# A change to a kernel

A Trainium2 kernel in Tile for eight cores. Each change is traced through the code before it is run; then its result is given, and at the end why.

## The inputs

From the reference program:

~~~python
kernel_name = 'mk_seq_preln_d1_jaxref_r8_88239e'
~~~

The reference program's inputs, by name, type and shape, before any split over the cores:

~~~text
L0_attn_x: bfloat16 [4, 1024, 128]
L0_attn_Wq: bfloat16 [128, 128]
L0_attn_bq: bfloat16 [128]
L0_attn_Wk: bfloat16 [128, 128]
L0_attn_bk: bfloat16 [128]
L0_attn_Wv: bfloat16 [128, 128]
L0_attn_bv: bfloat16 [128]
L0_attn_Wo: bfloat16 [128, 128]
L0_attn_bo: bfloat16 [128]
L0_ffn_ew: bfloat16 [6, 3]
L0_ffn_act_w: bfloat16 [6]
L0_ffn_We: bfloat16 [20, 128, 128]
L0_ffn_be: bfloat16 [20, 128]
L0_ffn_Wq: bfloat16 [6, 128, 128]
L0_ffn_Wk: bfloat16 [6, 128, 128]
L0_ffn_Wv: bfloat16 [6, 128, 128]
L0_ffn_Wo: bfloat16 [6, 128, 128]
L0_ffn_ln_g: bfloat16 [128]
L0_ffn_ln_b: bfloat16 [128]
~~~

## The kernel

This version passes the check below. Parts that the changes do not touch are left out, as marked.

~~~python
from contextlib import ExitStack
import concourse.bass as bass
from concourse import mybir
from concourse.masks import make_identity
F32 = mybir.dt.float32
BF = mybir.dt.bfloat16
AF = mybir.ActivationFunctionType
ALU = mybir.AluOpType
AX = mybir.AxisListType
N_NODE = 6
EQ, EK, EV, IK, IV = [], [], [], [], []
_l = 0
for _c in range(N_NODE):
    _n = min(_c + 1, 5)
    EQ.append(_l + _n - 1)
    EK.append(_l)
    EV.append(_l + _n // 2)
    IK.append(_c - _n)
    IV.append(_c - _n + _n // 2)
    _l += _n
R_BQ, R_BV, R_BO, R_G, R_B = 20, 21, 22, 23, 24
NVEC = 25
N_PT = 6
SHIFT = 40.0 * 8 ** 0.5
BOUND2 = (100.0 ** 2 * 8) / 1.03
class Ring:
    def __init__(self, n):
        self.n, self.hist = n, []
class Slot:
    def __init__(self, ring):
        self.ring, self.freed = ring, None
class Op:
    __slots__ = ("t", "eng", "dur", "fn", "alloc", "free", "mode", "wait", "deps", "succ", "left", "ready", "i", "st", "lane", "alt")
SWITCH, ISSUE = 110, 60
TUNE = dict(E=7.4, EJ=1.1, PV=16.0, PJ=3.7, KV=9.0, VV=10.9, SL=150, MP=2, LP=0, ER=1, FM=3.3, QM=31.9, NO=-6.6, CT=9.4, Q=23.5, OUT=-11.7, SK=1, U=17.0, E0=11.0, EP=0.0, XV=2.3, XA=18.3)
LAT = {"P": 190, "A": 190, "V": 150, "G": 150}
SAME = {"P": 0, "A": 60, "V": 120, "G": 100}
class Plan:
    def __init__(self):
        self.ops, self.writer, self.readers = [], {}, {}
    def op(self, t, eng, dur, fn, r=(), w=(), alloc=(), free=(), mode=None, wait=0, lane=None):
        o = Op()
        o.lane = lane
        o.t, o.eng, o.dur, o.fn, o.alloc, o.free, o.mode, o.wait = t, eng, dur, fn, alloc, free, mode, wait
        o.alt = dict(zip("AV", dur)) if eng == "X" else None
        o.deps, o.succ, o.ready, o.i = set(), [], 0.0, len(self.ops)
        for k in r:
            if k in self.writer:
                o.deps.add(self.writer[k])
            self.readers.setdefault(k, []).append(o)
        for k in w:
            if k in self.writer:
                o.deps.add(self.writer[k])
            o.deps.update(self.readers.pop(k, ()))
            self.writer[k] = o
        o.deps.discard(o)
        self.ops.append(o)
        return o
    def order(self):
        free = {"P": 0.0, "A": 0.0, "V": 0.0, "G": 0.0}
        mode, lanes = None, [0.0, 0.0]
# ... lines 62 to 70 left out
        while len(out) < len(self.ops):
            best = None
            for e, cs in cand.items():
# ... lines 74 to 90 left out
                m = min(x[0] for x in lst)
                def key(x):
                    p = x[1]
                    t = p.t
                    if p.alt:
                        t += TUNE["XV"] if e == "V" else TUNE["XA"]
                    if e == "P":
                        if p.mode != mode:
                            t += TUNE["MP"]
                        elif p.lane is not None and lanes[p.lane] >= lanes[1 - p.lane]:
                            t += TUNE["LP"]
                    return (t, p.i)
# ... lines 103 to 131 left out
            for n in o.succ:
                n.left -= 1
                lat = SAME[o.eng] if n.eng == o.eng else LAT[o.eng]
                n.ready = max(n.ready, end + lat + n.wait)
                if not n.left:
                    for x in "AV" if n.alt else n.eng:
# ... lines 138 to 142 left out
def input_shard_spec():
    return {"L0_attn_x": (("core_a", "core_b"), None, None)}
def kernel(tc, ins, outs):
# ... lines 146 to 151 left out
    with ExitStack() as es:
        const = es.enter_context(tc.sbuf_pool(name="const", bufs=1))
        wk = es.enter_context(tc.sbuf_pool(name="wk", bufs=2))
        ptp = es.enter_context(tc.sbuf_pool(name="ptp", bufs=N_PT))
        psB = es.enter_context(tc.psum_pool(name="psB", bufs=3))
# ... lines 157 to 159 left out
        for key in ("x", 0, 1, 2, "f"):
            for h in range(2):
                rx[key, h] = const.tile([128, 8, 256], BF, name=f"rx{key}_{h}")
# ... lines 163 to 171 left out
        xo = const.tile([128, 4, 128], BF, name="xo")
        xt = const.tile([128, 4, 128], BF, name="xt")
# ... lines 174 to 177 left out
        w0 = const.tile([128, 4, 128], BF, name="w0")
        for i, n in enumerate(("Wq", "Wk", "Wv", "Wo")):
            (nc.scalar, nc.sync)[i % 2].dma_start(out=w0[:, i, :], in_=ins["L0_attn_" + n][:, :])
        vec = const.tile([NVEC, 128], BF, name="vec")
# ... lines 182 to 190 left out
        sc = const.tile([1, 24], BF, name="sc")
        nc.sync.dma_start(out=sc[:, 0:18], in_=ins["L0_ffn_ew"][:, :].flatten().unsqueeze(0))
        nc.sync.dma_start(out=sc[:, 18:24], in_=ins["L0_ffn_act_w"][:].unsqueeze(0))
        We = const.tile([128, 20, 128], BF, name="We")
        nc.sync.dma_start(out=We[:], in_=ins["L0_ffn_We"][:, :, :].rearrange("e i o -> i e o"))
        WF = {}
        for n in ("Wq", "Wk", "Wv", "Wo"):
            WF[n] = const.tile([128, 6, 128], BF, name="F" + n)
# ... lines 199 to 209 left out
        def evac(o, i, bias=None, eng="a"):
            if eng == "v":
                if bias is None:
                    nc.vector.tensor_copy(o, i)
                else:
                    nc.vector.tensor_scalar(o, i, bias, None, op0=ALU.add)
            elif bias is None:
                nc.scalar.activation(o, i, AF.Copy)
            else:
                nc.scalar.activation(o, i, AF.Identity, bias=bias)
        ident = const.tile([128, 128], BF, name="ident")
        make_identity(nc, ident[:])
        mhalf = const.tile([128, 8], F32, name="mhalf")
        nc.gpsimd.memset(mhalf[:], -0.5)
        ones = const.tile([1, 128], BF, name="ones")
# ... lines 225 to 227 left out
        WQ0 = const.tile([128, 16, 32], BF, name="WQ0")
        WK0 = const.tile([128, 16, 32], BF, name="WK0")
        IQ0 = const.tile([128, 16, 32], BF, name="IQ0")
        WVO0 = const.tile([128, 2, 128], BF, name="WVO0")
# ... lines 232 to 235 left out
        def norm_stats(src_list, eps, n):
            mv = wk.tile([128, n, 2], F32, name="mv", tag=f"mv{n}")
            for i, s in enumerate(src_list):
                st = wk.tile([128, 6], F32, name="st", tag="st", bufs=4)
                nc.vector.bn_stats(st[:], s)
                nc.vector.bn_aggr(mv[:, i, :], st[:])
            ve = wk.tile([128, n], F32, name="ve", tag=f"ve{n}")
            nc.gpsimd.tensor_scalar(ve[:], mv[:, :, 1], eps, None, op0=ALU.add)
            rs = wk.tile([128, n], F32, name="rs", tag=f"rs{n}")
            nc.gpsimd.tensor_tensor(rs[:], ve[:], mhalf[:, 0:n], op=ALU.pow)
            return mv, rs
        def pmt(shape, dt=F32):
            return psM.tile(shape, dt, name="pm")
# ... lines 249 to 257 left out
        hT = [const.tile([128, 512], BF, name=f"hT{s}") for s in range(2)]
        sts = [norm_stats([src[:, t, :] for t in range(4)], 1e-5, 4) for src in (xo, xt)]
        kone[8] = const.tile([128, 1], F32, name="kone8")
        nc.vector.tensor_reduce(out=kone[8][:], in_=idv[:, :, 8:9], axis=AX.XY, op=ALU.add)
        mean_w = const.tile([128, 1], BF, name="mean_w")
        nc.vector.memset(mean_w[:], -1.0 / 1024)
        nhm = const.tile([128, 1], F32, name="nhm")
        hTc = [const.tile([128, 512], BF, name=f"hTc{s}") for s in range(2)]
        pmean = psA.tile([128, 1], F32, name="acc")
        pts = []
        for s, src in ((0, xo), (1, xt)):
            mv, rs = sts[s]
            hb = wk.tile([128, 4, 128], BF, name="hb")
            pt = psB.tile([128, 512], BF, name="B")
            pts.append(pt)
            for t in range(4):
                nc.vector.tensor_scalar(
                    hb[:, t, :], src[:, t, :], mv[:, t, 0:1], rs[:, t : t + 1], op0=ALU.subtract, op1=ALU.mult
                )
                nc.tensor.transpose(pt[:, t * 128 : (t + 1) * 128], hb[:, t, :], ident[:])
                nc.tensor.matmul(pmean[:], hb[:, t, :], mean_w[:], start=(s + t == 0), stop=(s == 1 and t == 3))
            evac(hT[s][:], pt[:])
        evac(nhm[:], pmean[:], eng="v")
        for s in range(2):
            evac(hTc[s][:], pts[s][:], bias=nhm[:], eng="v")
        vT = const.tile([128, NVEC], BF, name="vT")
        bQ0 = const.tile([128, 4], F32, name="bQ0")
        bQB = const.tile([128, 4], F32, name="bQB")
        nkone = const.tile([128, 1], F32, name="nkone")
        scb = const.tile([128, 24], F32, name="scb")
        bcs = const.tile([128, 3, 128], F32, name="bcs")
        xb = const.tile([128, 4, 128], F32, name="xb")
        pv = psA.tile([128, NVEC + 1], BF, name="acc")
        nc.tensor.transpose(pv[:, 0:NVEC], vec[:], ident[0:NVEC, 0:NVEC])
        evac(vT[:], pv[:, 0:NVEC], eng="v")
        pb = psA.tile([128, 32], F32, name="acc")
# ... lines 294 to 303 left out
        def op(*a, **k):
            return plan.op(*a, **k)
        RB, RACC, RPM, RPT = Ring(3), Ring(2), Ring(1), Ring(N_PT)
        accb = psA.tile([128, 2, 256], F32, name="acc")
        n_acc = [0]
        def pm_op(t, pe_dur, build, r, w, evacs, ring=None):
            sl = Slot(ring or RPM)
            box = {}
            def pe():
                box["p"] = build()
            p = op(t, "P", pe_dur, pe, r=r, w=[sl], alloc=[sl], mode=128)
            es_ = []
            for i, (eng, dur, fn, r2, w2) in enumerate(evacs):
                e = op(
                    t,
                    eng,
                    dur,
                    (lambda e, fn=fn: fn(box["p"], e)) if eng == "X" else (lambda fn=fn: fn(box["p"])),
                    r=[sl] + list(r2),
                    w=w2,
                    free=[sl] if i == len(evacs) - 1 else [],
                )
                es_.append(e)
                p.deps |= e.deps
            p.deps -= set(es_)
            p.deps.discard(p)
            return box
        def xdur(n, bias):
            return (50 + 0.834 * n + (93 if bias else 0), 66 + 1.042 * n + (60 if bias else 0))
        def ev(n, o, bias, w, r=()):
            return ("X", xdur(n, bias), lambda p, e: evac(o(), p, bias=bias() if bias else None, eng=e), r, w)
        def make_k(t, KT, kn, g, s, WK, src, dk, r):
            def build():
                pk = pmt([128, 512])
                nc.tensor.matmul(pk[:], WK()[:, g * 128 : (g + 1) * 128], src(), start=True, stop=True)
                return pk[:]
# ... lines 340 to 347 left out
        def make_v(t, V, vn, s, H, dk, WV, src, r):
            def build():
                pk = pmt([128, 4, H, dk])
                for t in range(4):
                    nc.tensor.matmul(
                        pk[:, t, :, :].rearrange("p h d -> p (h d)"),
                        src()[:, t * 128 : (t + 1) * 128],
                        WV(),
                        start=True,
                        stop=True,
                    )
                return pk[:]
            pm_op(t, 430, build, r, [], [ev(512, lambda: V[:, 4 * s : 4 * s + 4, :, 0:dk], None, [("V", vn, s)])])
        class Unit:
            def __init__(self, name, dk, G, scale, WQ, bQ, src, KT, kn, V, vn):
                self.name, self.dk, self.G, self.scale = name, dk, G, scale
                self.WQ, self.bQ, self.src = WQ, bQ, src
                self.KT, self.kn, self.V, self.vn = KT, kn, V, vn
                self.QT, self.QM, self.m2 = {}, {}, {}
                self.PT, self.acc = {}, {}
                self.ctx = None
            def q(self, t, gs, r):
                def build():
                    pq = pmt([128, len(gs), 256])
                    for i, g in enumerate(gs):
                        nc.tensor.matmul(
                            pq[:, i, :], self.WQ()[:, g * 128 : (g + 1) * 128], self.src(), start=True, stop=True
                        )
                    return pq
                def out(p, i, g, eng):
                    self.QT[g] = wk.tile([128, 256], BF, name="QT", tag="QT", bufs=10)
                    evac(self.QT[g][:], p[:, i, :], bias=self.bQ()[:, g : g + 1], eng=eng)
                pm_op(
                    t,
                    215 * len(gs),
                    build,
                    r,
                    [],
                    [
                        ("X", xdur(256, 1), lambda p, e, i=i, g=g: out(p, i, g, e), (), [("QT", self.name, g)])
                        for i, g in enumerate(gs)
                    ],
                )
            def s_step(self, t, g, qt, pr, kh):
                dk, nm = self.dk, self.name
                sl = Slot(RB)
                box = {}
                def pe():
                    if g not in self.m2:
                        self.m2[g] = wk.tile([128, 2, 2, 2, 2], F32, name="m2", tag="m2", bufs=6)
                    S = box["S"] = psB.tile([128, 2, 512], F32, name="B")
                    for jj in range(2):
                        j = 2 * pr + jj
                        nc.tensor.matmul(
                            S[:, jj, :],
                            self.QT[g][32 * j : 32 * j + 32, qt * 128 : (qt + 1) * 128],
                            self.KT[32 * j : 32 * j + 32, g, kh * 512 : (kh + 1) * 512],
                            start=True,
                            stop=True,
                            tile_position=(32 * j, 0),
                        )
                op(t, "P", 430, pe, r=[("QT", nm, g), ("K", self.kn, g, kh)], w=[sl], alloc=[sl], mode=32, lane=pr)
                op(
                    t,
                    "V",
                    1131,
                    lambda: nc.vector.reduce_max(self.m2[g][:, kh, qt, pr, :], box["S"][:], axis=AX.X),
                    r=[sl],
                    w=[("m2", nm, g, qt, pr, kh)],
                    free=[sl],
                )
            def fin_max(self, t, g, qt):
                dk, nm = self.dk, self.name
                def f():
                    nc.vector.tensor_reduce(
                        out=mx[dk, g % 2][:, qt, :, dk],
                        in_=self.m2[g][:, :, qt, :, :].rearrange("p k a b -> p (a b) k"),
                        axis=AX.X,
                        op=ALU.max,
                        negate=True,
                    )
                op(
                    t,
                    "V",
                    80,
                    f,
                    r=[("m2", nm, g, qt, b, c) for b in range(2) for c in range(2)],
                    w=[("M", dk, g % 2, qt)],
                )
            def qm(self, t, g, qt, r):
                qs = slice(qt * 128, (qt + 1) * 128)
                def build():
                    M = mx[self.dk, g % 2]
                    pq = pmt([128, 128])
                    nc.tensor.matmul(
                        pq[:], self.WQ()[:, g * 128 : (g + 1) * 128], self.src()[:, qs], start=True, stop=False
                    )
                    nc.tensor.matmul(
                        pq[:], M[:, qt, :, :].rearrange("p j r -> p (j r)"), ident[:], start=False, stop=True
                    )
                    return pq
                def out(p, e):
                    if g not in self.QM:
                        self.QM[g] = wk.tile([128, 256], BF, name="QM", bufs=4)
                    evac(self.QM[g][:, qs], p[:], bias=self.bQ()[:, g : g + 1], eng=e)
# ... lines 453 to 460 left out
            def e_step(self, t, g, qt, pr, kq):
# ... lines 462 to 470 left out
                def pe():
                    if first:
                        self.PT[g, pr].tile = ptp.tile([128, 2, 8, 256], BF, name="PT")
                    ST = box["S"] = psB.tile([128, 2, 512], F32, name="B")
                    for kk in range(4):
                        for jj in range(2):
                            j = 2 * pr + jj
                            kt = 4 * kq + kk
                            nc.tensor.matmul(
                                ST[:, jj, kk * 128 : (kk + 1) * 128],
                                self.KT[32 * j : 32 * j + 32, g, kt * 128 : (kt + 1) * 128],
                                self.QM[g][32 * j : 32 * j + 32, qs],
                                start=True,
                                stop=True,
                                tile_position=(32 * j, 0),
                            )
                def act():
                    nc.scalar.activation(
                        self.PT[g, pr].tile[:, :, 4 * kq : 4 * kq + 4, qs],
                        box["S"][:].rearrange("p j (k q) -> p j k q", k=4),
                        AF.Exp,
                        scale=self.scale,
                    )
# ... lines 494 to 504 left out
                op(t, "A", 904, act, r=[sl], w=[("PT", nm, g, pr, qt, kq)], free=[sl])
            def pv(self, t, g, pr, qt, jj):
                nm = self.name
                first = (pr, qt, jj) == (TUNE["ER"], 0, 0)
                alloc = []
                if first:
                    self.acc[g] = Slot(RACC)
                    alloc = [self.acc[g]]
                def pe():
                    if first:
                        o = accb[:, n_acc[0] % 2, 0 : 8 * (self.dk + 1)]
                        n_acc[0] += 1
                        self.acc[g].tile = o.rearrange("p (a j d) -> p a j d", a=2, j=4)
                    j = 2 * pr + jj
                    for kt in range(8):
                        nc.tensor.matmul(
                            self.acc[g].tile[:, qt, j, :],
                            self.PT[g, pr].tile[:, jj, kt, qt * 128 : (qt + 1) * 128],
                            self.V[:, kt, 4 * g + j, :],
                            start=(kt == 0),
                            stop=(kt == 7),
                        )
# ... lines 527 to 540 left out
            def norm(self, t, g):
                dk, nm = self.dk, self.name
                box = {}
                def f1():
                    acc = self.acc[g].tile
                    rc = box["rc"] = wk.tile([128, 2, 4, 1], F32, name="rc", bufs=4)
                    nc.vector.reciprocal(rc[:], acc[:, :, :, dk : dk + 1])
                def f2():
                    acc = self.acc[g].tile
                    if self.ctx is None:
                        self.ctx = wk.tile([128, 2, 4 * self.G, dk], BF, name="ctx", tag="ctx", bufs=3)
                    nc.vector.tensor_tensor(
                        out=self.ctx[:, :, 4 * g : 4 * g + 4, :],
                        in0=acc[:, :, :, 0:dk],
                        in1=box["rc"][:].to_broadcast([128, 2, 4, dk]),
                        op=ALU.mult,
                    )
# ... lines 558 to 560 left out
            def make_cT(self, t):
                def build():
                    pc = pmt([128, 256], BF)
                    for qt in range(2):
                        nc.tensor.transpose(
                            pc[:, qt * 128 : (qt + 1) * 128],
                            self.ctx[:, qt, :, :].rearrange("p h d -> p (h d)"),
                            ident[:],
                        )
                    return pc
                def out(p, e):
                    self.cT = wk.tile([128, 256], BF, name="cT", bufs=4)
                    evac(self.cT[:], p[:], eng=e)
                pm_op(
                    t,
                    200,
                    build,
                    [("ctx", self.name, g) for g in range(self.G)],
                    [],
                    [("X", xdur(256, 0), out, (), [("cT", self.name)])],
                )
            def attention(self, T0, qr, bounded=False):
                T = TUNE
                for g in range(self.G):
                    t0 = T0 + 8 * g
                    for qt in range(2):
                        for i in range(4):
                            pr, kh = (i % 2, i // 2) if T["SK"] else divmod(i, 2)
                            if not bounded:
                                self.s_step(t0 + 4 * qt + i, g, qt, pr, kh)
                        if not bounded:
                            self.fin_max(t0 - T["FM"], g, qt)
                            self.qm(t0 - T["QM"], g, qt, qr)
                        for i in range(4):
                            pr, kq = divmod(i, 2)
                            if T["SK"]:
                                pr, kq = kq, pr
                            if T["ER"]:
                                pr = 1 - pr
                            e0 = T["E0"] if bounded else T["E"]
                            self.e_step(t0 + 4 * qt + e0 + T["EJ"] * i, g, qt, pr, kq)
                        for pr in (1, 0) if T["ER"] else (0, 1):
                            for jj in range(2):
                                self.pv(
                                    t0 + 4 * qt + T["PV"] + T["PJ"] * (1 - pr if T["ER"] else pr) + jj / 2, g, pr, qt, jj
                                )
                    self.norm(t0 - T["NO"], g)
                self.make_cT(T0 - T["CT"])
        KT0 = const.tile([128, 4, 1024], BF, name="KT0")
        V0 = const.tile([128, 8, 16, 9], BF, name="V0")
        x1 = const.tile([128, 4, 128], F32, name="x1")
        x1b = const.tile([128, 4, 128], F32, name="x1b")
        nT = {}
        for c in range(-1, 5):
            w = 2 if c <= 2 else 1
            nT[c] = [const.tile([128, w, 256], BF, name=f"n{c+1}_{h}") for h in range(2)]
        def nsrc(c, h):
            return nT[c][h][:].rearrange("p a q -> p (a q)")
        def send(t, key, h, src, r):
            op(
                t,
                "G",
                400,
                lambda: cc.remote_dma_broadcast_einops(
                    rx[key, h][:], src(), remote_sem=sem[key, h], repeat="R p f -> S p R f"
                ),
                r=r,
                w=[("sent", key, h)],
            )
        def receive(t, key, h, dst):
            def f():
                cc.wait_inc(sem[key, h], 16, acquire=[rx[key, h][:]])
                nc.gpsimd.tensor_copy(dst(), rx[key, h][:, bass.ds(partner, 1), :].rearrange("p r f -> p (r f)"))
            op(t, "G", 500, f, r=[("sent", key, h)], w=[("nT", key, h, 1)], wait=4500)
        def bias_rows_pe():
            pbo = pmt([128, 3, 128])
# ... lines 637 to 648 left out
        def xb_add():
            nc.gpsimd.tensor_tensor(xb[:], bcs[:, 0:1, :].to_broadcast([128, 4, 128]), xo[:], op=ALU.add)
        for i in range(2):
            mx[8, i] = const.tile([128, 2, 4, 32], BF, name=f"mx8_{i}")
            nc.gpsimd.memset(mx[8, i][:], 0.0)
        nc.gpsimd.memset(V0[:, :, :, 8:9], 1.0)
        for i in range(2):
            mx[16, i] = const.tile([128, 2, 4, 32], BF, name=f"mx16_{i}")
            nc.gpsimd.memset(mx[16, i][:], 0.0)
        kone[16] = const.tile([128, 1], F32, name="kone16")
# ... lines 659 to 675 left out
        for u in U0:
            for g in range(4):
                u.QM[g] = const.tile([128, 256], BF, name=f"Q0_{u.name[1]}_{g}")
        def q0(t, h):
            u = U0[h]
            def build():
                pq = psB.tile([128, 2, 512], F32, name="B")
                pq = pq[:].rearrange("p a (b q) -> p (a b) q", b=2)
                for g in range(4):
                    nc.tensor.matmul(
                        pq[:, g, :], WQ0f[:, g * 128 : (g + 1) * 128], u.src(), start=True, stop=True
                    )
                return pq
            def out(p, g, eng):
                evac(u.QM[g][:], p[:, g, :], bias=bQB[:, g : g + 1], eng=eng)
# ... lines 691 to 702 left out
        def k0(t, g):
            def build():
                pk = psB.tile([128, 2, 512], F32, name="B")
                for s in range(2):
                    nc.tensor.matmul(pk[:, s, :], WK0f[:, g * 128 : (g + 1) * 128], hTc[s][:], start=True, stop=True)
                return pk[:].rearrange("p s k -> p (s k)")
# ... lines 709 to 717 left out
        def v0(t):
            def build():
                pv = psB.tile([128, 2, 512], F32, name="B")
                pv = pv[:].rearrange("p s (t h d) -> p (s t) h d", t=4, d=8)
                for t in range(8):
                    nc.tensor.matmul(
                        pv[:, t, :, :].rearrange("p h d -> p (h d)"),
                        hT[t // 4][:, (t % 4) * 128 : (t % 4 + 1) * 128],
                        WVO0[:, 0, :],
                        start=True,
                        stop=True,
                    )
                return pv
            pm_op(t, 500, build, [], [], [ev(1024, lambda: V0[:, :, :, 0:8], None, [("V", "L0", 0), ("V", "L0", 1)])], ring=RB)
        sq = const.tile([128, 12, 128], F32, name="sq")
        nrm = const.tile([128, 12, 16], F32, name="nrm")
        mqk = const.tile([128, 2], BF, name="mqk")
        mx2 = const.tile([1, 2], F32, name="mx2")
        prod = const.tile([1, 1], F32, name="prod")
        flag = const.tile([1, 1], mybir.dt.int32, name="flag")
        WQc, WKc = WQ0[:, :, 0:8], WK0[:, :, 0:8]
        def bound(t):
            for b, (src, Wc) in enumerate(((0, WQc), (0, WKc), (1, WKc))):
                sl = Slot(RB)
                box = {}
                def pe(src=src, Wc=Wc, b=b, box=box):
                    S = box["S"] = psB.tile([128, 2, 512], F32, name="B")
                    for i in range(4):
                        o = S[:, 0, i * 128 : (i + 1) * 128]
                        h_ = (hTc if b else hT)[src]
                        nc.tensor.matmul(o, h_[:, i * 128 : (i + 1) * 128], Wc, start=True, stop=(b > 0))
                        if b == 0:
                            nc.tensor.matmul(
                                o,
                                ident[0:NVEC, R_BQ : R_BQ + 1].to_broadcast([NVEC, 128]),
                                vec[:],
                                start=False,
                                stop=True,
                            )
                def square(b=b, box=box):
                    nc.scalar.activation(
                        sq[:, 4 * b : 4 * b + 4, :], box["S"][:, 0, :].rearrange("p (a c) -> p a c", a=4), AF.Square
                    )
                op(t, "P", 500, pe, w=[sl], alloc=[sl], mode=128)
                op(t, "A", 478, square, r=[sl], w=[("sq", b)], free=[sl])
                op(
                    t,
                    "V",
                    600,
                    lambda b=b: nc.vector.tensor_reduce(
                        out=nrm[:, 4 * b : 4 * b + 4, :].rearrange("p a h -> p (a h)"),
                        in_=sq[:, 4 * b : 4 * b + 4, :].rearrange("p a (h d) -> p (a h) d", d=8),
                        axis=AX.X,
                        op=ALU.add,
                    ),
                    r=[("sq", b)],
                    w=[("nrm", b)],
                )
            def mxs():
                for i, (lo, hi) in enumerate(((0, 4), (4, 12))):
                    nc.vector.reduce_max(mqk[:, i : i + 1], nrm[:, lo:hi, :].rearrange("p a h -> p (a h)"), axis=AX.X)
            op(t, "V", 330, mxs, r=[("nrm", b) for b in range(3)], w=["mqk"])
            def tr():
                p = pmt([1, 2, 128], BF)
                for i in range(2):
                    nc.tensor.transpose(p[:, i, :], mqk[:, i : i + 1], ident[:])
                return p
            def fin_(p):
                nc.vector.reduce_max(mx2[:], p[:], axis=AX.X)
                nc.vector.tensor_tensor(out=prod[:], in0=mx2[:, 0:1], in1=mx2[:, 1:2], op=ALU.mult)
                nc.vector.tensor_scalar(flag[:], prod[:], BOUND2, None, op0=ALU.is_gt)
            pm_op(t, 100, tr, ["mqk"], [], [("V", 700, fin_, (), ["flag"])])
        def true_max():
            for h in range(2):
                for g in range(4):
                    u = U0[h]
                    m2 = wk.tile([128, 2, 2, 2, 2], F32, name="m2", tag="m2", bufs=6)
                    for qt in range(2):
                        for pr in range(2):
                            for kh in range(2):
                                S = psB.tile([128, 2, 512], F32, name="B")
# ... lines 799 to 809 left out
                    M = mx[8, g % 2]
# ... lines 811 to 827 left out
        def stats_ops(t, u, srcs, eps, r, w):
            def f1():
                u.mv = wk.tile([128, 2, 2], F32, name="mv", tag="mvu", bufs=3)
                u.bst = wk.tile([128, 2, 6], F32, name="bst", bufs=3)
                for i, s in enumerate(srcs()):
                    nc.vector.bn_stats(u.bst[:, i, :], s)
            def f2():
                for i in range(2):
                    nc.vector.bn_aggr(u.mv[:, i, :], u.bst[:, i, :])
            def f3():
                ve = wk.tile([128, 2], F32, name="ve", tag="veu", bufs=3)
                nc.gpsimd.tensor_scalar(ve[:], u.mv[:, :, 1], eps, None, op0=ALU.add)
                u.rs = wk.tile([128, 2], F32, name="rs", tag="rsu", bufs=3)
                nc.gpsimd.tensor_tensor(u.rs[:], ve[:], mhalf[:, 0:2], op=ALU.pow)
# ... lines 842 to 844 left out
        def l0_out(t, h):
            u = U0[h]
            def build():
                po = pmt([128, 2, 128])
                for qt in range(2):
                    nc.tensor.matmul(
                        po[:, qt, :], u.cT[:, qt * 128 : (qt + 1) * 128], WVO0[:, 1, :], start=True, stop=True
                    )
                return po
            def add(p):
                nc.vector.tensor_tensor(
                    out=x1[:, 2 * h : 2 * h + 2, :], in0=p[:], in1=xb[:, 2 * h : 2 * h + 2, :], op=ALU.add
                )
            pm_op(t, 250, build, [("cT", u.name)], [], [("V", 340, add, ["xb"], [("x1", h)])])
            stats_ops(t, u, lambda: [x1[:, 2 * h + i, :] for i in range(2)], 1e-5, [("x1", h)], f"l0{h}")
            def nb():
                u.nb = wk.tile([128, 2, 128], BF, name="nb")
                for i in range(2):
                    nc.vector.tensor_scalar(
                        u.nb[:, i, :],
                        x1[:, 2 * h + i, :],
                        u.mv[:, i, 0:1],
                        u.rs[:, i : i + 1],
                        op0=ALU.subtract,
                        op1=ALU.mult,
                    )
            op(t, "V", 350, nb, r=[f"l0{h}rs", f"l0{h}mv", ("x1", h)], w=[("nb", h)])
            def build2():
                pc = pmt([128, 256], BF)
                for i in range(2):
                    nc.tensor.transpose(pc[:, i * 128 : (i + 1) * 128], u.nb[:, i, :], ident[:])
                return pc[:]
# ... lines 877 to 894 left out
        W = [dict() for _ in range(N_NODE)]
        def prep(c, t, ring=None):
            w = W[c]
            pst = (lambda sh, dt=F32: psB.tile(sh, dt, name="B")) if ring else pmt
            def pool1():
                w["WeS"] = const.tile([128, 3, 128], BF, name=f"WeS{c}")
                for i, e in enumerate((EQ[c], EK[c], EV[c])):
                    nc.gpsimd.tensor_scalar(
                        w["WeS"][:, i, :], We[:, e, :], scb[:, 3 * c + i : 3 * c + i + 1], None, op0=ALU.mult
                    )
            def pool2():
                w["Wo"] = const.tile([128, 128], BF, name=f"WoS{c}")
                nc.gpsimd.tensor_scalar(w["Wo"][:], WF["Wo"][:, c, :], scb[:, 18 + c : 19 + c], None, op0=ALU.mult)
                w["sl"] = wk.tile([128, 2, 8, 32], BF, name="sl", bufs=3)
                nc.gpsimd.memset(w["sl"][:], 0.0)
            def pool3():
                for i, n in enumerate(("Wq", "Wk")):
                    nc.gpsimd.tensor_copy(w["sl"][:, i, :, 0:16], WF[n][:, c, :].rearrange("p (h d) -> p h d", d=16))
                w["bes"] = wk.tile([128, 2], BF, name="bes", bufs=3)
                for i, (e, k) in enumerate(((EQ[c], 3 * c), (EV[c], 3 * c + 2))):
                    nc.gpsimd.tensor_scalar(
                        w["bes"][:, i : i + 1], vT[:, e : e + 1], scb[:, k : k + 1], None, op0=ALU.mult
                    )
# ... lines 918 to 920 left out
            def b1():
                pw = pst([128, 3, 128], BF)
                for i in range(3):
                    nc.tensor.transpose(pw[:, i, :], w["WeS"][:, i, :], ident[:])
                w["WeT"] = wk.tile([128, 3, 128], BF, name="WeT", bufs=3)
                return pw[:]
            pm_op(t + 2, 300, b1, [("WeS", c)], [], [ev(384, lambda: w["WeT"][:], None, [("WeT", c)])], ring=ring)
            def b2():
                pw = pst([128, 2, 256])
                for i in range(2):
                    nc.tensor.matmul(
                        pw[:, i, :],
                        w["WeT"][:, i, :],
                        w["sl"][:, i, :, :].rearrange("p h r -> p (h r)"),
                        start=True,
                        stop=True,
                    )
                w["QK"] = const.tile([128, 2, 256], BF, name=f"WQK{c}")
                return pw[:]
# ... lines 940 to 955 left out
            def e3(pw):
                w["V"] = const.tile([128, 128], BF, name=f"WV{c}")
                evac(w["V"][:], pw[:, 0:128], eng="v")
                w["bQ"] = const.tile([128, 2], F32, name=f"bQn{c}")
                evac(w["bQ"][:], pw[:, 128:130], eng="v")
                w["tv"] = wk.tile([128, 1], BF, name="tv", bufs=3)
                evac(w["tv"][:], pw[:, 130:131], eng="v")
            pm_op(t + 4, 300, b3, [("WeT", c), ("sl", c)], [], [("V", 400, e3, (), [("WV", c), ("bQ", c)])], ring=ring)
            def b4():
                pw = pst([128, 1])
                nc.tensor.matmul(pw[:], w["Wo"][:], w["tv"][:], start=True, stop=True)
                return pw
            def e4(pw):
                w["bN"] = const.tile([128, 1], F32, name=f"bN{c}")
                nc.vector.tensor_tensor(out=w["bN"][:], in0=pw[:], in1=w["bes"][:, 0:1], op=ALU.add)
# ... lines 971 to 973 left out
        b5r = const.tile([1, 128], BF, name="b5r")
        def prep5(t):
            b5 = const.tile([128, 2], BF, name="b5")
            op(t, "V", 80, lambda: nc.vector.tensor_copy(b5[:, 0:1], W[5]["bN"][:]), r=[("bN", 5)], w=["b5"])
            def build():
                p5 = pmt([1, 128], BF)
                nc.tensor.transpose(p5[:], b5[:, 0:1], ident[:])
                return p5[:]
            pm_op(t, 100, build, ["b5"], [], [ev(128, lambda: b5r[:], None, ["b5r"])])
# ... lines 983 to 996 left out
        KTs = [const.tile([128, 2, 1024], BF, name=f"KT_{i}") for i in range(2)]
        Vs = [const.tile([128, 8, 8, 17], BF, name=f"V_{i}") for i in range(2)]
        for v in Vs:
            nc.gpsimd.memset(v[:, :, :, 16:17], 1.0)
        fin = const.tile([128, 4, 128], BF, name="fin")
        def nk(t, c, g, s):
            make_k(
                t,
                KTs[c % 2],
                c % 2,
                g,
                s,
                lambda: W[c]["QK"][:, 1, :],
                lambda: nsrc(IK[c], s),
                16,
                [("QK", c), ("nT", IK[c], s, 0), ("nT", IK[c], s, 1)],
            )
        def nv(t, c, s):
            make_v(
                t,
                Vs[c % 2],
                c % 2,
                s,
                8,
                16,
                lambda: W[c]["V"][:],
                lambda: nsrc(IV[c], s),
                [("WV", c), ("nT", IV[c], s, 0), ("nT", IV[c], s, 1)],
            )
        UN = {}
        for c in range(N_NODE):
            for h in range(2):
                UN[c, h] = Unit(
                    (c, h),
                    16,
                    2,
                    0.25,
                    (lambda c=c: W[c]["QK"][:, 0, :]),
                    (lambda c=c: W[c]["bQ"]),
                    (lambda c=c, h=h: nT[c - 1][h][:, 0, :]),
                    KTs[c % 2],
                    c % 2,
                    Vs[c % 2],
                    c % 2,
                )
        def node_out(t, c, h):
            def build():
                po = pmt([128, 256])
                nc.tensor.matmul(po[:], W[c]["WeS"][:, 0, :], nT[c - 1][h][:, 0, :], start=True, stop=False)
                nc.tensor.matmul(po[:], W[c]["Wo"][:], UN[c, h].cT[:], start=False, stop=True)
                return po[:]
            pm_op(
                t,
                300,
                build,
                [("nT", c - 1, h, 0), ("cT", (c, h)), ("Wo", c)],
                [],
                [ev(256, lambda: nT[c][h][:, 0, :], lambda: W[c]["bN"][:], [("nT", c, h, 0)], [("bN", c)])],
            )
            if c <= 2:
                send(t, c, h, lambda: nT[c][h][:, 0, :], [("nT", c, h, 0)])
                receive(t, c, h, lambda: nT[c][h][:, 1, :])
        def final(t, h):
            c = 5
            u = UN[c, h]
            sl = Slot(RPM)
            def pe():
                q = nT[4][h][:, 0, :]
                po = u.po = pmt([128, 2, 128])
                for i in range(2):
                    ts_ = slice(i * 128, (i + 1) * 128)
                    nc.tensor.matmul(po[:, i, :], q[:, ts_], W[c]["WeS"][:, 0, :], start=True, stop=False)
                    nc.tensor.matmul(po[:, i, :], u.cT[:, ts_], W[c]["Wo"][:], start=False, stop=False)
                    nc.tensor.matmul(po[:, i, :], ones[:], b5r[:], start=False, stop=True)
# ... lines 1071 to 1073 left out
            def f1():
                u.tmp = wk.tile([128, 2, 128], F32, name="tmp")
                for i in range(2):
                    nc.vector.scalar_tensor_tensor(
                        out=u.tmp[:, i, :],
                        in0=u.po[:, i, :],
                        scalar=u.mv[:, i, 0:1],
                        in1=bcs[:, 1, :],
                        op0=ALU.subtract,
                        op1=ALU.mult,
                    )
            def f2():
                for i in range(2):
                    nc.vector.scalar_tensor_tensor(
                        out=f[:, i, :],
                        in0=u.tmp[:, i, :],
                        scalar=u.rs[:, i : i + 1],
                        in1=x1b[:, 2 * h + i, :],
                        op0=ALU.mult,
                        op1=ALU.add,
                    )
# ... lines 1095 to 1097 left out
        def final_store(h):
            cc.wait_inc(sem["f", h], 16, acquire=[rx["f", h][:]])
            rows = out[:, :, :].rearrange("b s d -> (b s) d").rearrange("(r m t p) d -> p m t r d", r=8, m=2, t=2)
            for t in range(2):
                (nc.sync, nc.scalar if h else nc.sync)[t].dma_start(
                    out=rows[:, h, t, :, :], in_=rx["f", h][:, :, t * 128 : (t + 1) * 128]
                )
# ... lines 1105 to 1114 left out
        RB, RACC, RPM, RPT = Ring(3), Ring(2), Ring(1), Ring(N_PT)
# ... lines 1116 to 1129 left out
        def node_kv(c, t):
            for s in range(2):
                for g in range(2):
                    nk(t, c, g, s)
            for s in range(2):
                nv(t + TUNE["VV"], c, s)
        B0 = 64
        for c in range(N_NODE):
            Tc = B0 + 2 * TUNE["U"] * c
            node_kv(c, Tc - TUNE["KV"])
            for h in range(2):
                UN[c, h].q(Tc + TUNE["U"] * h - TUNE["Q"], [0, 1], [("nT", c - 1, h, 0), ("QK", c), ("bQ", c)])
                UN[c, h].attention(Tc + TUNE["U"] * h, [("nT", c - 1, h, 0), ("QK", c), ("bQ", c)])
                if c < 5:
                    node_out(Tc + TUNE["U"] * h - TUNE["OUT"], c, h)
                else:
                    final(Tc + TUNE["U"] * h - TUNE["OUT"], h)
                    op(Tc + 100, "G", 300, lambda h=h: final_store(h), r=[("sent", "f", h)], wait=4500)
        for o in plan.order():
            o.fn()
# ... lines 1150 to 1152 left out
~~~

## The check

Each version is built for the chip and then run in the instruction-level simulator with its race detector on. The run must end, and the outputs must be finite and agree with the reference within bounds. A version can fail by a data race, a semaphore race, a deadlock, NaN or inf, wrong values, a read of memory that it has not written, or a refusal by the build. The simulator fills memory that was never written with NaN and refuses most reads of bytes that still belong to an earlier tile. Tile gives a tile its slot at its first write; tiles of one tag take their slots in the order in which the code first writes them, while other ready work may be reordered; a deadlock over slots is found when the kernel is built.

## Change 1, to the kernel above

~~~diff
--- before.py
+++ after.py
@@ -32,7 +32,8 @@
 class Op:
     __slots__ = ("t", "eng", "dur", "fn", "alloc", "free", "mode", "wait", "deps", "succ", "left", "ready", "i", "st", "lane", "alt")
 SWITCH, ISSUE = 110, 60
-TUNE = dict(E=7.4, EJ=1.1, PV=16.0, PJ=3.7, KV=9.0, VV=10.9, SL=150, MP=2, LP=0, ER=1, FM=3.3, QM=31.9, NO=-6.6, CT=9.4, Q=23.5, OUT=-11.7, SK=1, U=17.0, E0=11.0, EP=0.0, XV=2.3, XA=18.3)
+TUNE = dict(E=7.4, EJ=1.1, PV=17.1, PJ=3.0, KV=9.0, VV=9.4, SL=150, MP=4, LP=0, ER=1, FM=5.1, QM=29.4, NO=22.8, CT=-23.2, Q=3.9, OUT=-17.6, SK=1, PN=2, PG=0.2, KP=0.0, U=16.9, E0=9.1, EP=0.0, XV=25.5, XA=16.3)
+T_PAIRS = ((), (1,), (1, 3), (1, 2, 3), (0, 1, 2, 3))
 LAT = {"P": 190, "A": 190, "V": 150, "G": 150}
 SAME = {"P": 0, "A": 60, "V": 120, "G": 100}
 class Plan:
@@ -267,7 +268,7 @@
         pts = []
         for s, src in ((0, xo), (1, xt)):
             mv, rs = sts[s]
-            hb = wk.tile([128, 4, 128], BF, name="hb")
+            hb = wk.tile([128, 512], BF, name="hb", tag="junk", bufs=2)[:].rearrange("p (t d) -> p t d", t=4)
             pt = psB.tile([128, 512], BF, name="B")
             pts.append(pt)
             for t in range(4):
@@ -366,6 +367,7 @@
                 self.QT, self.QM, self.m2 = {}, {}, {}
                 self.PT, self.acc = {}, {}
                 self.ctx = None
+                self.KP = None
             def q(self, t, gs, r):
                 def build():
                     pq = pmt([128, len(gs), 256])
@@ -416,6 +418,67 @@
                     w=[("m2", nm, g, qt, pr, kh)],
                     free=[sl],
                 )
+            def pm_step(self, t, t2, g, qt, pr):
+                nm = self.name
+                box = {}
+                def m2():
+                    if g not in self.m2:
+                        self.m2[g] = wk.tile([128, 2, 2, 2, 2], F32, name="m2", tag="m2", bufs=6)
+                    return self.m2[g]
+                def pe(i):
+                    S = box[i] = psB.tile([128, 2, 512], F32, name="B")
+                    for jj in range(2):
+                        r0 = 32 * (2 * pr + jj)
+                        nc.tensor.matmul(
+                            S[:, jj, :],
+                            self.QT[g][r0 : r0 + 32, qt * 128 : (qt + 1) * 128],
+                            self.KP[r0 : r0 + 32, i, :],
+                            start=True,
+                            stop=True,
+                            tile_position=(r0, 0),
+                        )
+                def absolute():
+                    box["d"] = wk.tile([128, 2, 512], F32, name="ab", tag="ab", bufs=2)
+                    nc.scalar.activation(box["d"][:], box[1][:], AF.Abs)
+                def reduce():
+                    for jj in range(2):
+                        junk = wk.tile([128, 512], BF, name="junk", tag="junk", bufs=2)
+                        nc.vector.tensor_tensor_reduce(
+                            out=junk[:],
+                            in0=box[0][:, jj, :],
+                            in1=box["d"][:, jj, :],
+                            scale=0.5,
+                            scalar=-3.0e38,
+                            op0=ALU.add,
+                            op1=ALU.max,
+                            accum_out=m2()[:, 0, qt, pr, jj : jj + 1],
+                        )
+                op(
+                    t,
+                    "G",
+                    100,
+                    lambda: nc.gpsimd.memset(m2()[:, 1, qt, pr, :], -3.0e38),
+                    r=[("QT", nm, g)],
+                    w=[("m2", nm, g, qt, pr, 1)],
+                )
+                key = (nm, g, qt, pr)
+                for i in (1, 0):
+                    sl = Slot(RB)
+                    op(
+                        t if i else t2,
+                        "P",
+                        430,
+                        lambda i=i: pe(i),
+                        r=[("QT", nm, g), ("KP", self.kn, i)] + ([] if i else [("Sd",) + key]),
+                        w=[sl] + ([("Sd",) + key] if i else []),
+                        alloc=[sl],
+                        mode=32,
+                        lane=pr,
+                    )
+                    if i:
+                        op(t, "A", 904, absolute, r=[sl], w=[("ab",) + key], free=[sl])
+                    else:
+                        op(t2, "V", 1225, reduce, r=[sl, ("ab",) + key], w=[("m2", nm, g, qt, pr, 0)], free=[sl])
             def fin_max(self, t, g, qt):
                 dk, nm = self.dk, self.name
                 def f():
@@ -586,7 +649,10 @@
                     for qt in range(2):
                         for i in range(4):
                             pr, kh = (i % 2, i // 2) if T["SK"] else divmod(i, 2)
-                            if not bounded:
+                            if self.KP is not None and g == 0 and 2 * qt + pr in T_PAIRS[T["PN"]]:
+                                if kh == 0:
+                                    self.pm_step(t0 + 4 * qt + i, t0 + 4 * qt + i + T["PG"], g, qt, pr)
+                            elif not bounded:
                                 self.s_step(t0 + 4 * qt + i, g, qt, pr, kh)
                         if not bounded:
                             self.fin_max(t0 - T["FM"], g, qt)
@@ -729,7 +795,6 @@
                     )
                 return pv
             pm_op(t, 500, build, [], [], [ev(1024, lambda: V0[:, :, :, 0:8], None, [("V", "L0", 0), ("V", "L0", 1)])], ring=RB)
-        sq = const.tile([128, 12, 128], F32, name="sq")
         nrm = const.tile([128, 12, 16], F32, name="nrm")
         mqk = const.tile([128, 2], BF, name="mqk")
         mx2 = const.tile([1, 2], F32, name="mx2")
@@ -755,8 +820,9 @@
                                 stop=True,
                             )
                 def square(b=b, box=box):
+                    box["q"] = wk.tile([128, 2, 512], F32, name="sq", tag="ab", bufs=2)
                     nc.scalar.activation(
-                        sq[:, 4 * b : 4 * b + 4, :], box["S"][:, 0, :].rearrange("p (a c) -> p a c", a=4), AF.Square
+                        box["q"][:, 0, :].rearrange("p (a c) -> p a c", a=4), box["S"][:, 0, :].rearrange("p (a c) -> p a c", a=4), AF.Square
                     )
                 op(t, "P", 500, pe, w=[sl], alloc=[sl], mode=128)
                 op(t, "A", 478, square, r=[sl], w=[("sq", b)], free=[sl])
@@ -764,9 +830,9 @@
                     t,
                     "V",
                     600,
-                    lambda b=b: nc.vector.tensor_reduce(
+                    lambda b=b, box=box: nc.vector.tensor_reduce(
                         out=nrm[:, 4 * b : 4 * b + 4, :].rearrange("p a h -> p (a h)"),
-                        in_=sq[:, 4 * b : 4 * b + 4, :].rearrange("p a (h d) -> p (a h) d", d=8),
+                        in_=box["q"][:, 0, :].rearrange("p (a d) -> p a d", d=8),
                         axis=AX.X,
                         op=ALU.add,
                     ),
@@ -1023,6 +1089,27 @@
                 lambda: nsrc(IV[c], s),
                 [("WV", c), ("nT", IV[c], s, 0), ("nT", IV[c], s, 1)],
             )
+        KPs = [const.tile([128, 2, 512], BF, name=f"KP_{i}") for i in range(2)]
+        def node_kp(t, c):
+            def neg():
+                W[c]["KN"] = wk.tile([128, 128], BF, name="KN")
+                nc.gpsimd.tensor_scalar(W[c]["KN"][:], W[c]["QK"][:, 1, 0:128], -1.0, None, op0=ALU.mult)
+            op(t, "G", 400, neg, r=[("QK", c)], w=[("KN", c)])
+            for i in range(2):
+                def build(i=i):
+                    pk = pmt([128, 512])
+                    Wk_ = W[c]["QK"][:, 1, 0:128]
+                    nc.tensor.matmul(pk[:], Wk_, nsrc(IK[c], 0), start=True, stop=False)
+                    nc.tensor.matmul(pk[:], W[c]["KN"][:] if i else Wk_, nsrc(IK[c], 1), start=False, stop=True)
+                    return pk[:]
+                pm_op(
+                    t,
+                    860,
+                    build,
+                    [("QK", c), ("KN", c)] + [("nT", IK[c], a, b) for a in range(2) for b in range(2)],
+                    [],
+                    [ev(512, lambda i=i: KPs[c % 2][:, i, :], None, [("KP", c % 2, i)])],
+                )
         UN = {}
         for c in range(N_NODE):
             for h in range(2):
@@ -1039,6 +1126,8 @@
                     Vs[c % 2],
                     c % 2,
                 )
+                if c > 0 and TUNE["PN"]:
+                    UN[c, h].KP = KPs[c % 2]
         def node_out(t, c, h):
             def build():
                 po = pmt([128, 256])
@@ -1137,6 +1226,8 @@
         for c in range(N_NODE):
             Tc = B0 + 2 * TUNE["U"] * c
             node_kv(c, Tc - TUNE["KV"])
+            if c > 0 and TUNE["PN"]:
+                node_kp(Tc - TUNE["KV"] + TUNE["KP"], c)
             for h in range(2):
                 UN[c, h].q(Tc + TUNE["U"] * h - TUNE["Q"], [0, 1], [("nT", c - 1, h, 0), ("QK", c), ("bQ", c)])
                 UN[c, h].attention(Tc + TUNE["U"] * h, [("nT", c - 1, h, 0), ("QK", c), ("bQ", c)])
~~~

### Trace

1. The diff, in order.
 - `TUNE` gets new numbers and the keys `PN`, `PG`, `KP`. `T_PAIRS` is new.
 - `hb` becomes a view of a `[128, 512]` BF tile of tag `junk`, 2 buffers.
 - `Unit` gains `self.KP = None`.
 - `pm_step` is new. It touches two `B` PSUM tiles, `ab` (F32 `[128,2,512]`, 2 buffers), `junk` and `m2`.
 - `attention` picks `pm_step` for some pairs.
 - The constant `sq` goes; squares now use an `ab` tile.
 - `node_kp` writes `KN` (wk, 2 buffers) and `KPs` (two `[128,2,512]` BF).
 - Nodes 1 to 5 get `KP`, and the main loop calls `node_kp`.

2. Tuning keys. `T["PN"]`, `T["PG"]` and `TUNE["KP"]` all exist, and the older names keep an entry. `T_PAIRS[2]` is `(1, 3)`. The `t` values are priorities; the printed `op` builds dependencies from `r` and `w` in code order. `norm` at `t0 - 22.8` has a smaller priority than its inputs, but it cannot precede them if it lists them; that list and most of `order` are left out.

3. `hb`. A buffer is 512 × 2 = 1024 bytes, as before. `hb[:, t, :]` is 128 contiguous elements. Two `hb` are first written, s = 0 then 1, and all later `junk` are VectorE writes. Does the first `junk` overwrite an `hb` that TensorE still reads? It waits for the release of `hb`, which follows its transposes and `pmean` matmuls; these wait on nothing later. Closed.

4. Which steps are replaced. With `SK=1`, `pr, kh = i % 2, i // 2`. For g = 0, qt = 0: i=0 gives pair 0, the plain step; i=1 gives pair 1, kh=0, so `pm_step`; i=2 is plain; i=3 is pair 1, kh=1, skipped. For qt = 1 pair 3 is replaced the same way. For g = 1 all are plain. Node 0 has `KP` None, and L0 units never get one.

5. Arithmetic. `node_kp` with i=0 gives Wk·k0 + Wk·k1; with i=1 `KN` = −Wk gives the difference. The step forms 0.5·(S0 + |S1|), which is the larger of the two half scores for each of 512 key pairs, and the maximum over these is the maximum over 1024 keys. `scale=0.5` after the add and the start value −3.0e38 fit that, if the instruction applies them so; the Trainium skill does not say.

6. Indices. IK for c=1..4 is −1, and for c=5 is 0, both with w = 2, so `nsrc` is 512 wide. `KP[r0:r0+32, i, :]` with r0 = 64, 96 for pr = 1 matches `QT[g]` rows at g = 0, and `QK[:, 1, 0:128]` is the g = 0 block. The row tile positions 64 and 96 write S[:, 0] and S[:, 1], each 512 F32 = 2048 bytes, one bank each. Two row tiles in one bank would collide, by the Trainium skill's page on PSUM; here they use different banks.

7. Does KP lack an additive row that KT carries? The lines of `make_k` that evacuate are partly left out. The slot `sl` is zeroed and filled only in 0:16, so weight rows 16..31 of each head give zero. The maximum is only a shift, and the denominator comes from the same exponentials, so a rounding difference of bf16 in KP cancels.

8. `m2` entries. The reduce writes `[:, 0, qt, pr, jj]`, and the Pool memset fills `[:, 1, qt, pr, :]` with −3.0e38. `fin_max` reads keys b, c over 0 and 1, i.e. `("m2", nm, g, qt, pr, kh)`. Both key kinds are written by `pm_step`, before `fin_max` is added. The maximum over k takes the finite real score. No unwritten byte is read. Both creators guard with `if g not in self.m2`, so one tile serves whichever runs first.

9. Operand legality. `in0` is PSUM and `in1` is SBUF, so only one PSUM tensor input, as the Trainium skill's page on PSUM requires. GpSimd touches only SBUF: `m2`, `KN`, `QK`. `AF.Abs` reads PSUM and writes SBUF. `accum_out` is F32 and only the discarded `junk` is BF16. Both SBUF and output start at partition 0.

10. PSUM groups in `node_kp`. The tile is 512 F32, one bank, with `start=True, stop=False` then `start=False, stop=True` in one build. Nothing between them uses that bank. `KN` is read under `("KN", c)`, written by `neg` after `("QK", c)`. `KPs[c % 2]` is rewritten by c+2; the readers `("KP", kn, i)` of node c are registered earlier, and `pm_op` merges evacuation dependencies into the matmul. Closed.

11. Slots of `B`. Difference i=1 takes one, freed by `absolute`. Sum i=0 takes another, freed by `reduce`. `Sd` puts the sum's matmul after the difference's, so the absolute can run without the sum. No hold-and-wait within one step.

12. Slots of `ab`, which the plan does not model. Can a third `absolute` wait for the first `reduce` while that waits for a `B` slot held by the third difference? That needs three differences issued before the first sum. The sum's priority is 0.2 after its difference and the next difference is 4 later, so for the usual order the sum goes first. The two differences of one unit are 16.9 away from the next unit's. The selection lines of `order` are partly left out, so this is likely rather than proven.

13. `sq` as `ab`. Three squares share two slots. The third waits for the first `tensor_reduce`, which needs only the first square. The read `box["q"][:, 0, :]` in groups of 8 gives 64, equal to `nrm`'s 4 × 16. Only half 0 is written and read. The default-bound lambdas bind each `box`. No other printed reader of `sq` remains.

14. Space per partition. `ab` adds 8 KiB, `KPs` 4 KiB, `KN` 0.5 KiB; `sq` frees 6 KiB; `junk` replaces `hb` evenly. Net +6.5 KiB. The total is not formed here.

15. Weighing. No fault is certain. The riskiest new access is the reduce's read of `box["d"]` and the `B` tile with `ab` at two buffers; `Sd` and `("ab",) + key` order it, and the small `PG` keeps sums beside their differences. What remains is a slot cycle from the new order, then space. The forecast is a pass.

Verdict before the run: it passes the check (chance of passing: 77 in 100).

### Result

The version deadlocked.

~~~text
concourse.bass_interp.DeadlockException: Deadlock detected!
Tile KN_1353 (needed by I-1354, InstTensorScalarPtr from kernel.py::1096) is waiting for a slot of tag 'KN' (without tag= or offset=, a tile's tag is its name) of pool 'wk' (bufs=2); all of that tag's slots are held by KN_1058, KN_1200.
If the tiles on a line above must be live at the same time, raise bufs= for their tag or give some of them another tag.
Core 0, ins I-1494, InstTensorScalarPtr from kernel.py::1096 deadlocked waiting for instruction I-1354, InstTensorScalarPtr from kernel.py::1096 to start in instruction I-1494
Core 0, ins I-1634, InstTensorScalarPtr from kernel.py::1096 deadlocked waiting for instruction I-1494, InstTensorScalarPtr from kernel.py::1096 to start in instruction I-1634
Core 0, ins I-1713, InstTensorTensor from kernel.py::1054 deadlocked waiting for instruction I-1634, InstTensorScalarPtr from kernel.py::1096 to start in instruction I-1713
Core 0, ins I-1731, InstTensorScalarPtr from kernel.py::905 deadlocked waiting for instruction I-1713, InstTensorTensor from kernel.py::1054 to start in instruction I-1731
Core 0, ins I-1733, InstTensorTensor from kernel.py::907 deadlocked waiting for instruction I-1731, InstTensorScalarPtr from kernel.py::905 to complete in instruction I-1733
Core 0, ins I-1779, InstTensorScalarPtr from kernel.py::929 deadlocked waiting for instruction I-1733, InstTensorTensor from kernel.py::907 to complete in instruction I-1779
Core 0, ins I-1780, InstTensorScalarPtr from kernel.py::929 deadlocked waiting for instruction I-1733, InstTensorTensor from kernel.py::907 to complete in instruction I-1780
Core 0, ins I-1780, InstTensorScalarPtr from kernel.py::929 deadlocked waiting for instruction I-1779, InstTensorScalarPtr from kernel.py::929 to start in instruction I-1780
Core 0, ins I-1782, InstTensorTensor from kernel.py::1036 deadlocked waiting for instruction I-1780, InstTensorScalarPtr from kernel.py::929 to start in instruction I-1782
[cut]
~~~

## Trying a fix

The message says that KN_1353, the third `KN`, needs one of two slots held by KN_1058 and KN_1200. Pool instructions I-1354, I-1494 and I-1634 are the `neg` writes of nodes 3, 4 and 5. Each `neg` needs only `("QK", c)`, so likely the plan runs it once that node's weights exist. Behind them, via I-1713 in left-out lines, stand I-1731 and I-1733, the `f3` statistics. VectorE's `nb` (I-1779, I-1780) needs those; likely it feeds `nT[-1]`. Node 1's `KP` matmuls read `KN` with `nT[-1]`, so its slot cannot come free: a cycle set off by `name="KN"` with the pool's two buffers. All five negations may precede the first read, so five slots are needed. Reordering through `t` would promise nothing. Other new early Pool writes, the `m2` memsets, wait for `QT`.

~~~diff
--- before.py
+++ after.py
@@ -1093,5 +1093,5 @@
         def node_kp(t, c):
             def neg():
-                W[c]["KN"] = wk.tile([128, 128], BF, name="KN")
+                W[c]["KN"] = wk.tile([128, 128], BF, name="KN", bufs=5)
                 nc.gpsimd.tensor_scalar(W[c]["KN"][:], W[c]["QK"][:, 1, 0:128], -1.0, None, op0=ALU.mult)
             op(t, "G", 400, neg, r=[("QK", c)], w=[("KN", c)])
~~~

`node_kp` runs for c = 1 to 5, so five slots leave no `KN` write waiting for a release, whatever order the plan takes. The cost is three more slots of 256 bytes, 768 bytes per partition. The first deadlock may have hidden a cycle over `ab` or `m2`, or a fault in the values of `tensor_tensor_reduce`; these risks are moderate, and a pass remains more likely. Chance of passing: 77 in 100.

The patched version was refused by the build.

~~~text
ValueError: Not enough space for pool "ptp" with 48 kb per partition, max_allocated=0 in MemoryType.SB. There was 47.625 kb per partition left
Pool allocated at kernel.py:156
~~~

### A second try, on top of the first

The run shows that the first cause was not tested: its patch fell short on space. Pool `ptp` needs 48 KiB per partition and finds 47.625, a lack of 384 bytes. The patch had added three `KN` slots of 128 × 2 = 256 bytes, 768 in all; without them 48.375 KiB remain, 384 bytes more than needed. That pays for one further slot at most, so five cannot fit and the two must suffice. The plan has to know of the reuse: `("KN", c)` names every node apart, so nothing holds `neg` of node 3 behind node 1's matmuls. With `("KN", c % 2)`, as `KP` already has it, the writer depends on the earlier readers of its parity, since `node_kp` is called in order of c. At most one `KN` per parity is then live.

~~~diff
--- before.py
+++ after.py
@@ -1093,7 +1093,7 @@
         def node_kp(t, c):
             def neg():
-                W[c]["KN"] = wk.tile([128, 128], BF, name="KN", bufs=5)
+                W[c]["KN"] = wk.tile([128, 128], BF, name="KN")
                 nc.gpsimd.tensor_scalar(W[c]["KN"][:], W[c]["QK"][:, 1, 0:128], -1.0, None, op0=ALU.mult)
-            op(t, "G", 400, neg, r=[("QK", c)], w=[("KN", c)])
+            op(t, "G", 400, neg, r=[("QK", c)], w=[("KN", c % 2)])
             for i in range(2):
                 def build(i=i):
@@ -1107,5 +1107,5 @@
                     860,
                     build,
-                    [("QK", c), ("KN", c)] + [("nT", IK[c], a, b) for a in range(2) for b in range(2)],
+                    [("QK", c), ("KN", c % 2)] + [("nT", IK[c], a, b) for a in range(2) for b in range(2)],
                     [],
                     [ev(512, lambda i=i: KPs[c % 2][:, i, :], None, [("KP", c % 2, i)])],
~~~

The space returns to the 48.375 KiB that `ptp` fitted in before. Each `neg` now comes in the plan after both matmuls of the node two before it, so its slot's last use precedes it and no Pool write waits on later work. The dependencies point only to ops added earlier, so the plan gains no cycle. The order of Pool ops shifts, and a cycle over `ab` or a wrong value could still show; a pass is likelier. Chance of passing: 80 in 100.

The patched version passed the check.

The run confirms that two `KN` slots suffice once `("KN", c % 2)` orders their reuse, and that the space fits; the patched version was not run on a chip. The patch cures the fault and keeps the whole change, giving up only early negations for nodes 3 to 5. "so five slots are needed" is false, and "the two must suffice" does not follow: two suffice with the order, and by the count a third fitted. The message shows that the `neg` writes stood in front of the statistics on Pool; that the readers of `KN` waited for those statistics through `nT[-1]` rests on left-out lines.

## Why change 1 failed

The rule that decides the case stands in the message and the notes on the check: a tile needs a free slot at its first write, and on a hand-ordered queue, as Pool's is here, instructions start in order, so a write that waits for a slot holds everything behind it. Before the change there was no `KN`. The printed Pool writes in `prep` to `sl` feed matmuls that read weights only, so their slots come free without `nT`.

On a chip. The build stops while the instructions are being ordered, so no program exists and nothing reaches a chip.

The trace in hindsight. Step 10 went wrong. It said "`KN` is read under `("KN", c)`, written by `neg` after `("QK", c)`" and ended "Closed". That checks who writes before the read, but not when the slot comes free. It left unasked whether `neg` of node 3 could be issued before node 1's matmuls.

The print shows that it could: five `neg` calls, two slots, no `alloc`, a dependency on weights alone, and a reader tied to `nT`. The selection in `order` is partly left out, but nothing printed in the dependencies forbids the bad order.

Step 12 asked just this question for `ab`, "which the plan does not model", and did not ask it for `KN`, also unmodelled. Step 14 counted only the bytes of `KN`. Step 15 did leave a slot cycle open, but it called the reduce's read of `box["d"]` the riskiest new access. The `ab` lines of step 12 are unchanged in the patched version, and it passed.

To carry over. When a change adds a pool tile with fewer buffers than writes to a hand-ordered queue, check whether each write past the buffer count depends on the last reader of the tile it replaces. If it does not, ask whether that reader needs something later on the same queue.
